# A change to a kernel

A Trainium2 kernel in raw Bass. Each change is traced through the code before it is run; then its result is given, and at the end why.

## The kernel

This version passes the check below. Parts that the changes do not touch are left out, as marked.

~~~python
from contextlib import ExitStack
import concourse.bass as bass
from concourse import mybir
from concourse.alu_op_type import AluOpType as ALU
ACT = mybir.ActivationFunctionType
AX = mybir.AxisListType
F32 = mybir.dt.float32
BF16 = mybir.dt.bfloat16
I32 = mybir.dt.int32
U16 = mybir.dt.uint16
P = 128
U = 16
# ... lines 13 to 23 left out
    def sem(self, name):
        self.sems.append(self.nc.alloc_semaphore(f"{name}_{self.number}"))
        return self.sems[-1]
# ... lines 27 to 42 left out
def tick(eng, ticks):
    eng.sem_inc(ticks, 1)
class Shapes:
    def __init__(s, n, d, edges, experts, hid0, gin_hid, hid1):
        s.N, s.D, s.E, s.X = n, d, edges, experts
        s.H0, s.HG, s.H1 = hid0, gin_hid, hid1
        s.NB = -(-n // P)
# ... lines 50 to 53 left out
        s.NT = -(-bound // U) * U
        s.R = 9
        s.NW = -(-((edges + s.NB * (2 * P - 1)) // (2 * P)) // s.R) * s.R
# ... lines 57 to 59 left out
    sb = lambda n, s, t: ctx.enter_context(nc.sbuf_tensor(n, s, t))
# ... lines 61 to 65 left out
    c.onesb = sb("onesb", [P, P], BF16)
# ... lines 67 to 94 left out
def edges(nc, sh, c, dram, src, dst, weight, x):
    NB, EP, PP, NT, D = sh.NB, sh.EP, sh.PP, sh.NT, sh.D
    FAR = float(1 << 18)
    tiles, size = (NT, sh.NW), (P, 2 * P)
    with Phase(nc) as cx:
        sb = lambda n, s, t: cx.enter_context(nc.sbuf_tensor(f"e_{n}", s, t))
        ps = lambda n, s: cx.enter_context(nc.psum_tensor(f"e_{n}", s, F32))
        sem = lambda n: cx.sem(f"e_{n}")
# ... lines 103 to 134 left out
        psB, psS, psL = ps("psB", [P, 2, 512]), ps("psS", [P, 2, 512]), ps("psL", [P, 512])
# ... lines 136 to 144 left out
        def _(s):
# ... lines 146 to 153 left out
            for z in range(2):
                s.dma_start(dram.spread[sh.E + z * P:sh.E + (z + 1) * P, :], padrow[:, :]).then_inc(stored, 16)
            s.dma_start(dram.rec[sh.E:sh.E + P, :], padrec[:, :]).then_inc(stored, 16)
            s.wait_ge(recs, 1)
            s.wait_ge(copied, 3)
            s.dma_start(dram.rec[0:sh.E, :].rearrange("(p t) f -> p (t f)", t=EP),
                        rec[0:PP, :, :].rearrange("p t f -> p (t f)")).then_inc(stored, 16)
            s.wait_ge(stored, 64)
        @block.gpsimd
        def _(g):
# ... lines 164 to 167 left out
            g.iota(ti[:, :], [[1, NT]], base=0, channel_multiplier=0).then_inc(iota_done, 1)
            def low(b):
                g.wait_ge(mid_done, b + 1)
                g.tensor_tensor(c.xs[:, b, 2, :], rest[:, b % 2, :], c.xs[:, b, 1, :], ALU.subtract).then_inc(low_done, 1)
            for b in range(NB):
# ... lines 173 to 175 left out
                g.tensor_tensor(rest[:, b % 2, :], c.xn[:, b, :], c.xs[:, b, 0, :], ALU.subtract).then_inc(rest_done, 1)
# ... lines 177 to 180 left out
        def _(v):
            n = Count()
            def after(ins):
                ins.then_inc(step, 1)
                v.wait_ge(step, n.next())
            v.memset(dk[:, EP:EP + 1], 1 << 20).then_inc(capped, 1)
            v.memset(pick[:, :], 0.0)
            after(v.memset(one[:, :], 1.0))
            v.memset(pick[:, NB - 1:NB], 1.0)
            v.scalar_tensor_tensor(rank[:, :], c.ident[:, :], -FAR, c.tri[:, :], ALU.mult, ALU.add).then_inc(made, 1)
            for k in range(2):
                if k == 0:
                    v.wait_ge(d_in, 32)
# ... lines 194 to 197 left out
                for b in range(NB):
                    v.tensor_scalar(hot(k, b), blk[0:PP, k, :], float(b), None, ALU.is_equal).then_inc(marked, 1)
# ... lines 200 to 203 left out
            after(v.tensor_tensor(offs[:, :], seen[:, :], psR[0:NB, 1, 0:EP], ALU.subtract))
# ... lines 205 to 270 left out
            for k in range(2):
                m = tiles[k]
                v.tensor_scalar(ends[:, k, 3:4], ends[:, k, 2:3], -float(size[k]), None, ALU.mult)
# ... lines 274 to 276 left out
            for k in range(2):
                m = tiles[k]
                v.tensor_scalar(col[:, k, 1, :], col[:, k, 1, :], ends[:, k, 3:4], None, ALU.add)
                v.scalar_tensor_tensor(past[:, k, 0:m], tf[0:NB, 0:m], ends[:, k, 2:3], past[:, k, 0:m], ALU.is_ge,
                                       ALU.subtract).then_inc(past_done, 1)
            for b in range(10, 18):
                nearest(b)
            def table(k):
                m = tiles[k]
                v.wait_ge(spread, k + 1)
# ... lines 287 to 296 stand in the diff
            nearest(18)
            nearest(19)
            table(1)
# ... lines 300 to 352 left out
        def _(a):
# ... lines 354 to 357 left out
            a.copy(sel[:, 1, :, :], eye).then_inc(made, 1)
            a.wait_ge(s_in, 16)
            a.copy(rec[0:PP, :, 0], sk[0:PP, :]).then_inc(copied, 1)
            a.wait_ge(d_in, 32)
            a.copy(rec[0:PP, :, 1], dk[0:PP, 0:EP]).then_inc(copied, 1)
            a.wait_ge(w_in, 16)
            a.copy(rec[0:PP, :, 2], wt[0:PP, :]).then_inc(copied, 1)
# ... lines 365 to 374 left out
            a.activation(sd[:, :], mv[:, :, 1], ACT.Sqrt, bias=c.eps[:, 0:1]).then_inc(sd_done, 1)
            a.wait_ge(shifted, 1)
            for b in range(NB + 2):
# ... lines 378 to 380 left out
                if 1 <= b <= NB:
                    a.wait_ge(norm_done, b)
                    a.copy(c.xs[:, b - 1, 0, :], c.xn[:, b - 1, :]).then_inc(hi_done, 1)
                if b >= 2:
                    a.wait_ge(rest_done, b - 1)
                    a.copy(c.xs[:, b - 2, 1, :], rest[:, b % 2, :]).then_inc(mid_done, 1)
def order_records(nc, sh, c, dram):
    NB, EP, PP = sh.NB, sh.EP, sh.PP
    with Phase(nc) as cx:
        sb = lambda n, s, t: cx.enter_context(nc.sbuf_tensor(f"or_{n}", s, t))
        block_of = sb("block", [PP, EP], I32)
# ... lines 392 to 396 left out
        at = sb("at", [PP, 1], I32)
        row = sb("row", [PP, 4], F32)
        step, placed, taken, sent, ticks = (cx.sem(n) for n in ("or_step", "or_placed", "or_taken", "or_sent", "or_ticks"))
        block = cx.enter_context(nc.Block())
        @block.vector
        def _(v):
# ... lines 403 to 408 left out
            with v.If_ne(falls, 0):
# ... lines 410 to 417 left out
                v.tensor_copy(placei[:, :], place[:, :]).then_inc(placed, 1)
        @block.gpsimd
        def _(g):
            falls = g.alloc_register("po_falls")
            g.load([falls], c.fall_count[0:1, 0:1])
            with g.If_ne(falls, 0):
                g.wait_ge(placed, 1)
                def column(t, first):
                    w = bass.ds(t, 1)
                    if not first:
                        g.wait_ge(sent, 16 * t)
                    g.tensor_copy(at[:, :], placei[:, w]).then_inc(taken, 1)
# ... lines 430 to 432 left out
                    g.indirect_dma_start(dram.rec, bass.IndirectOffsetOnAxis(ap=at[:, 0:1], axis=0), row[:, :], None,
                                         bounds_check=sh.E - 1, oob_is_err=False).then_inc(sent, 16)
                loop(g, EP, column)
                g.wait_ge(sent, 16 * EP)
# ... lines 437 to 439 left out
def spread_rows(nc, sh, c, dram, w0, b0):
    D, NB, NT, ROW = sh.D, sh.NB, sh.NT, sh.ROW
    KC, turns = D // P, NT // U
    assert turns == NB + 1
    with Phase(nc) as cx:
        sb = lambda n, s, t: cx.enter_context(nc.sbuf_tensor(n, s, t))
        ps = lambda n, s, t: cx.enter_context(nc.psum_tensor(n, s, t))
        sem = lambda n: cx.sem(n)
        ws, bias = sb("ws", [P, KC, D], F32), sb("bias0", [1, D], F32)
        xin, xT, real = sb("s_xin", [P, D], F32), sb("s_xT", [P, D], F32), sb("s_real", [P, 1], F32)
        psX, psO = ps("s_psX", [P, 512], F32), ps("s_psO", [P, 512], F32)
        w_in, picked, xturned, xT_done, down, taken = (sem(f"s_{n}") for n in ("w_in", "picked", "turned", "xT_done", "down", "taken"))
# ... lines 452 to 458 left out
        sent = [sem(f"sent{j}") for j in range(U)]
# ... lines 460 to 465 left out
        ticks = cx.sem("ticks")
        block = cx.enter_context(nc.Block())
        @block.sync
        def _(s):
            regs = [s.alloc_register(f"sp_st{j}") for j in range(U)]
            s.dma_start(ws[:, :, :], w0[0:D, :].rearrange("(k p) n -> p k n", p=P)).then_inc(w_in, 16)
            s.dma_start(bias[:, :], b0.rearrange("(o n) -> o n", o=1)).then_inc(w_in, 16)
            def turn(i, first):
                at = windows_of(nc, s, regs, c.start[0], i, sh.E)
                for j in range(U):
                    if not first:
                        s.wait_ge(key_done, U * i + j - U + 1)
                    s.dma_start(c.rec[:, bass.ds(U * i + j, 1), :],
                                dram.rec[bass.ds(at[j], P), :].rearrange("(p o) f -> p o f", o=1)).then_inc(rec_in[j], 16)
            loop(s, turns, turn)
        @block.vector
        def _(v):
            def turn(i, first):
                for j in range(U):
                    t = U * i + j
                    v.wait_ge(rec_in[j], 16 * i + 16)
                    if not first:
                        v.wait_ge(sent[j], 16 * i)
# ... lines 489 to 495 left out
            def take(i):
# ... lines 497 to 499 left out
                v.wait_ge(down, i)
# ... lines 501 to 506 left out
            v.tensor_scalar(real[:, :], c.part[:, :], float(sh.LAST), None, ALU.is_lt).then_inc(taken, 1)
# ... lines 508 to 510 left out
        def _(t):
            regs = [t.alloc_register(f"pe_b{j}") for j in range(U)]
# ... lines 513 to 528 left out
            def turn(i, first):
                for h in range(0, U, 2):
# ... lines 531 to 537 left out
                    if h == 4 and not first:
                        t.wait_ge(picked, i)
                        t.wait_ge(xT_done, i)
# ... lines 541 to 543 left out
                    if h == 10 and not first:
                        t.wait_ge(xT_done, i + 1)
# ... lines 546 to 548 left out
                        t.matmul(psO[:, 0:D], c.ones[0:1, :], bias[:, :], start=False, stop=True).then_inc(down, 1)
            t.sem_inc(xT_done, 1)
# ... lines 551 to 555 left out
        def _(a):
            def copy_pair(i, first, h):
                for j in (h, h + 1):
# ... lines 559 to 561 left out
                    a.copy(hotT[:, j, :], psH[:, j % 2, 0:P]).then_inc(hotT_done, 1)
# ... lines 563 to 568 left out
            def turn(i, first):
                for h in range(0, U, 2):
# ... lines 571 to 575 left out
                    if h == 0 and not first:
                        a.copy(xin[:, :], flat(c.xn[:, bass.ds(i - 1, 1), :])).then_inc(picked, 1)
                    if h == 6 and not first:
                        a.wait_ge(xturned, i)
                        a.copy(xT[:, :], psX[:, 0:D]).then_inc(xT_done, 1)
# ... lines 581 to 583 left out
        def _(g):
            def turn(i, first):
                for j in range(U):
                    g.wait_ge(pay_done, U * i + j + 1)
                    tick(g, ticks)
                    g.indirect_dma_start(dram.spread, bass.IndirectOffsetOnAxis(ap=place[:, j:j + 1], axis=0),
                                         pay[:, j, :], None, bounds_check=sh.E - 1, oob_is_err=False).then_inc(sent[j], 16)
            loop(g, turns, turn)
            for j in range(U):
                g.wait_ge(sent[j], 16 * turns)
def reduce_net(nc, sh, c, dram, w0):
    D, NB, ROW, R = sh.D, sh.NB, sh.ROW, sh.R
    KC, B, T = D // P, 5, 3
    turns = sh.NW // R
    with Phase(nc) as cx:
        sb = lambda n, s, t: cx.enter_context(nc.sbuf_tensor(f"r_{n}", s, t))
        ps = lambda n, s: cx.enter_context(nc.psum_tensor(f"r_{n}", s, F32))
        sem = lambda n: cx.sem(f"r_{n}")
        rows = sb("rows", [P, R, 2, ROW], F32)
# ... lines 603 to 610 left out
        (cleared, w_in, counted, keyed, ready, summed, added, picked, turned, nT_done, down, new, st_done, mv_done, sd_done,
         rs_done, normed, total) = (sem(n) for n in names)
        ticks = sem("ticks")
        bound = (sh.E + NB * (2 * P - 1)) // (2 * P)
        assert all(-(-bound * (k + 1) // NB) <= R * (k + 1) for k in range(NB)) and turns == NB
        block = cx.enter_context(nc.Block())
        def turns_of(eng, turn):
# ... lines 618 to 620 left out
            with eng.Fori(3, turns) as i:
                turn(i)
        def block_of(eng, reg, i):
            eng.load([reg], c.order[1][0:1, bass.ds(i + 1, 1)])
# ... lines 625 to 634 stand in the diff
                    s.dma_start(rows[:, j, :, :].rearrange("p o f -> p (o f)"),
                                dram.spread[bass.ds(at[j], 2 * P), :].rearrange("(p o) f -> p (o f)", o=2)).then_inc(row_in[j], 16)
                if isinstance(i, int) and i == 0:
                    s.dma_start(wn[:, :, :], w0[D:2 * D, :].rearrange("(k p) n -> p k n", p=P)).then_inc(w_in, 16)
            turns_of(s, turn)
        @block.gpsimd
        def _(g):
            reg, ahead = g.alloc_register("po_r"), g.alloc_register("po_r2")
            g.memset(c.agg[:, 10:20, 0:2 * D], 0.0).then_inc(cleared, 1)
            g.memset(c.colsum[:, :], 0.0).then_inc(total, 1)
            def keys(i, z):
                for j in range(z, z + T):
                    g.wait_ge(row_in[j], 16 * i + 16)
                if not (isinstance(i, int) and i == 0):
# ... lines 649 to 651 left out
                g.tensor_tensor(krel[:, z:z + T, :], rows[:, z:z + T, :, D], base, ALU.subtract).then_inc(keyed, 1)
# ... lines 653 to 680 left out
        def _(t):
# ... lines 682 to 695 left out
            def network(i, j):
# ... lines 697 to 704 left out
                elif j == 5:
# ... lines 706 to 709 left out
                    ins.then_inc(down, 1)
# ... lines 711 to 719 left out
        def _(a):
            ahead = a.alloc_register("ac_r2")
            nil = c.zero[:, 0:D].rearrange("p (o q) -> p o q", o=1).to_broadcast([P, 2 * (NB - 20), D])
            a.copy(c.agg[:, 20:NB, 0:2 * D].rearrange("p b (h q) -> p (b h) q", q=D), nil).then_inc(cleared, 1)
            def lift(i):
                a.wait_ge(turned, i + 1)
                a.copy(nT[:, :], psT[:, 0:D]).then_inc(nT_done, 1)
            def norm(i):
                b = block_of(a, ahead, i)
                a.wait_ge(mv_done, i)
                a.activation(sd[:, :], mv[:, 1:2], ACT.Sqrt, bias=c.eps[:, 0:1]).then_inc(sd_done, 1)
                a.wait_ge(rs_done, 2 * i)
                a.activation(flat(c.xn[:, b, :]), flat(c.x[:, b, :]), ACT.Identity, bias=shift[:, 0:1],
                             scale=rs[:, 0:1]).then_inc(normed, 1)
            lift(1)
            with a.Fori(2, turns + 1) as i:
                lift(i)
                norm(i - 1)
# ... lines 738 to 744 stand in the diff
            v.wait_ge(counted, 1)
            v.wait_ge(cleared, 3)
            def mark(i, z):
                v.wait_ge(keyed, i * (R // T) + z // T + 1)
                if not (isinstance(i, int) and i == 0):
# ... lines 750 to 753 left out
            def add(i, j):
                blk = v.snap(regs[j], min_val=0, max_val=NB - 1)
# ... lines 756 to 758 left out
                    v.wait_ge(added, R * i + j - 1)
                elif not (isinstance(i, int) and i == 0):
                    v.wait_ge(added, R * i - j)
# ... lines 762 to 768 stand in the diff
                v.wait_ge(new, i + 1)
                tick(v, ticks)
                v.bn_stats(st[:, :], x).then_inc(st_done, 1)
                v.wait_ge(st_done, i)
                tick(v, ticks)
# ... lines 774 to 779 left out
            def turn(i, last=False):
                first = isinstance(i, int) and i == 0
                if first:
                    mark(i, 0)
# ... lines 784 to 790 stand in the diff
                if not (isinstance(i, int) and i < 2):
                    finish(i - 1)
                mark(i, 2 * T)
# ... lines 794 to 802 left out
            with v.Fori(3, turns - 1) as i:
                turn(i)
            turn(turns - 1, last=True)
# ... lines 806 to 810 left out
def measure_rows(v, root, b, rows):
    v.bn_stats(flat(root.c.st[:, bass.ds(b, 1), :]), rows).then_inc(root.measured, 1)
class Root:
    def __init__(r, cx, c, sh):
        r.c, r.sh = c, sh
        r.sd = cx.enter_context(cx.nc.sbuf_tensor(f"sd_{cx.number}", [P, sh.NB], F32))
        r.measured, r.mv_done, r.sd_done = cx.sem("measured"), cx.sem("root_mv"), cx.sem("root_sd")
    def scalar(r, a):
        a.wait_ge(r.mv_done, 1)
        a.activation(r.sd[:, :], r.c.mv[:, :, 1], ACT.Sqrt, bias=r.c.eps[:, 0:1]).then_inc(r.sd_done, 1)
# ... lines 821 to 830 left out
    X = val.shape[-1]
# ... lines 832 to 841 left out
def route0(nc, sh, c, wr, br):
    D, X = sh.D, sh.X
    KC = D // P
    cap = float(-(-sh.N * 5 // (4 * X)))
    with Phase(nc) as cx:
        sb = lambda n, s, t: cx.enter_context(nc.sbuf_tensor(n, s, t))
        ps = lambda n, s, t: cx.enter_context(nc.psum_tensor(n, s, t))
        sem = lambda n: cx.sem(n)
# ... lines 850 to 855 left out
        down = sb("down", [P, 1, X], F32)
# ... lines 857 to 866 left out
        ticks = cx.sem("ticks")
        block = cx.enter_context(nc.Block())
        @block.sync
        def _(s):
            s.dma_start(wrt[:, :, :], wr.rearrange("(k p) n -> p k n", p=P)).then_inc(w_in, 16)
            s.dma_start(brt[:, :], br.partition_broadcast(P)).then_inc(w_in, 16)
# ... lines 873 to 883 left out
        def _(a):
            a.wait_ge(to_exp, 1)
            a.activation(ex[:, :], lg[:, 0, :], ACT.Exp, bias=col[:, 0:1], accum_out=col[:, 1:2]).then_inc(exp_done, 1)
            a.wait_ge(to_exp, 2)
            a.activation(ex[:, :], lg[:, 0, :], ACT.Exp, bias=col[:, 0:1], accum_out=col[:, 1:2]).then_inc(exp_done, 1)
# ... lines 889 to 927 left out
def ffn0(nc, sh, c, table, w1, b1, w2, b2, gamma, beta, eps1):
    D, NB, X, H = sh.D, sh.NB, sh.X, sh.H0
    KC, HC = D // P, H // P
    F, W = 2 * HC, 2 * P
# ... lines 932 to 934 left out
    with Phase(nc) as cx:
        sb = lambda n, s, t: cx.enter_context(nc.sbuf_tensor(f"f_{n}", s, t))
        ps = lambda n, s: cx.enter_context(nc.psum_tensor(f"f_{n}", s, F32))
        sem = lambda n: cx.sem(f"f_{n}")
# ... lines 939 to 942 left out
        xT, hT = sb("xT", [P, 2, KC, W], F32), sb("hT", [P, 2, F, W], F32)
# ... lines 944 to 950 left out
        w1_in, w2_in, g_in, eps_in, w2_done, b2_done, turned, xT_done, up, act, down = (sem(n) for n in names)
# ... lines 952 to 957 left out
        def _(sp):
            regs = [sp.alloc_register(f"sp_e{q}") for q in range(2)]
            sp.load(regs, c.expert[0:1, 0:2])
            e = [bass.ds(sp.snap(r, min_val=0, max_val=X - 1), 1) for r in regs]
            with nc.allow_non_contiguous_dma(reason="a few hundred biases"):
# ... lines 963 to 967 left out
                for q in range(2):
                    sp.dma_start(w2t[:, q * HC:(q + 1) * HC, :],
                                 w2[e[q], :, :].rearrange("o (h p) n -> p (o h) n", p=P)).then_inc(w2_in, 16)
                    sp.dma_start(b2t[:, q, :], b2[e[q], :].rearrange("o n -> (o n)").partition_broadcast(P)).then_inc(w2_in, 16)
            sp.dma_start(g_t[:, :], gamma.partition_broadcast(P)).then_inc(g_in, 16)
            sp.dma_start(be_t[:, 0, :], beta.partition_broadcast(P)).then_inc(g_in, 16)
            sp.dma_start(scale[:, 0:1], eps1.partition_broadcast(P)).then_inc(eps_in, 16)
            for lo, hi in groups:
                sp.wait_ge(normed, 2 * hi)
                sp.dma_start(table[lo * P:hi * P, :].rearrange("(b p) d -> p b d", p=P), c.agg[:, lo:hi, 0:D]).then_inc(stored, 16)
# ... lines 978 to 1033 left out
        def _(a):
            def copy(z):
                w = (groups[z][1] - groups[z][0]) * P
                a.wait_ge(turned, z + 1)
                if z >= 2:
                    a.wait_ge(up, banks * (z - 1))
                a.copy(xT[:, z % 2, :, 0:w], psT[:, :, 0:w]).then_inc(xT_done, 1)
            def gelu(z):
# ... lines 1042 to 1044 left out
                for q in range(banks):
                    a.wait_ge(up, banks * z + q + 1)
                    for h in (2 * q, 2 * q + 1):
                        ins = a.activation(hT[:, z % 2, h, 0:w], psH[:, q, (h % 2) * W:(h % 2) * W + w], ACT.Gelu,
                                           bias=b1t[:, h:h + 1])
# ... lines 1050 to 1147 left out
        sb = lambda n, s, t: cx.enter_context(nc.sbuf_tensor(f"{name}_{n}", s, t))
        sem = lambda n: cx.sem(f"{name}_{n}")
        m.c, m.sh, m.table, m.F, m.sums = c, sh, table, F, sums
        m.H, m.B = U // 2, 4
        m.turns = sh.NT // U
        m.rows = sb("grows", [P, U, F], F32)
# ... lines 1154 to 1162 left out
        m.ticks = sem("ticks")
# ... lines 1164 to 1205 left out
def gather_gin1(nc, sh, c, table, table2, w1a, b1a, w1b, b1b, w2a, eps2):
    D, NB, H = sh.D, sh.NB, sh.HG
    KC, HC = D // P, H // P
    with Phase(nc) as cx:
        sb = lambda n, s, t: cx.enter_context(nc.sbuf_tensor(f"g1_{n}", s, t))
        ps = lambda n, s: cx.enter_context(nc.psum_tensor(f"g1_{n}", s, F32))
        sem = lambda n: cx.sem(f"g1_{n}")
# ... lines 1213 to 1222 left out
        turned, xT_done, up1, act1, up2, act2 = (sem(n) for n in ("turned", "xT_done", "up1", "act1", "up2", "act2"))
        down, out_done, kept, stored = (sem(n) for n in ("down", "out_done", "kept", "stored"))
        block = cx.enter_context(nc.Block())
        @block.sync
        def _(s):
            reg = s.alloc_register("sp_g1")
# ... lines 1229 to 1301 left out
        def _(a):
            reg = a.alloc_register("ac_g1")
            a.wait_ge(w_in, 80)
            a.wait_ge(scaled, 1)
            def network(i):
# ... lines 1307 to 1309 left out
                a.copy(xin[:, :], flat(c.xn[:, bass.ds(blk, 1), :])).then_inc(picked, 1)
                a.wait_ge(turned, i - 1)
                a.copy(xT[:, :], psT[:, 0:D]).then_inc(xT_done, 1)
# ... lines 1313 to 1320 left out
                a.wait_ge(down, i - 1)
                if not (isinstance(i, int) and i == 2):
                    a.wait_ge(stored, 16 * i - 32)
                a.copy(out[:, :], psO[:, :]).then_inc(out_done, 1)
# ... lines 1325 to 1329 left out
        def _(v):
            regs = [v.alloc_register(f"ve_g1_{j}") for j in range(U)]
# ... lines 1332 to 1335 left out
def gather_sums(v, m, regs, after=None, late=None):
# ... lines 1337 to 1361 left out
def gather_gin2(nc, sh, c, table, b2a, w2b, b2b):
    D, NB, H = sh.D, sh.NB, sh.HG
    HC = H // P
    with Phase(nc) as cx:
        sb = lambda n, s, t: cx.enter_context(nc.sbuf_tensor(f"g2_{n}", s, t))
        ps = lambda n, s: cx.enter_context(nc.psum_tensor(f"g2_{n}", s, F32))
        sem = lambda n: cx.sem(f"g2_{n}")
        m = Gather(nc, cx, c, sh, "g2", table, H, c.agg)
        w, bh, bo = sb("w", [P, HC, D], F32), sb("bh", [P, HC], F32), sb("bo", [P, D], F32)
        hin, hT = sb("hin", [P, H], F32), sb("hT", [P, H], F32)
        psT, psO = ps("psT", [P, 512]), ps("psO", [P, 512])
        names = ("w_in", "picked", "turned", "act", "down", "taken", "step")
        w_in, picked, turned, act, down, taken, step = (sem(n) for n in names)
# ... lines 1375 to 1377 left out
        def _(s):
            with nc.allow_non_contiguous_dma(reason="a few hundred biases"):
                s.dma_start(w[:, :, :], w2b.rearrange("(k p) n -> p k n", p=P)).then_inc(w_in, 16)
                s.dma_start(bh[:, :], b2a.rearrange("(h p) -> p h", p=P)).then_inc(w_in, 16)
                s.dma_start(bo[:, :], b2b.partition_broadcast(P)).then_inc(w_in, 16)
# ... lines 1383 to 1386 left out
        def _(t):
# ... lines 1388 to 1397 left out
            def last(i, z):
# ... lines 1399 to 1403 left out
                if z:
                    ins.then_inc(down, 1)
# ... lines 1406 to 1419 left out
        def _(a):
            reg = a.alloc_register("ac_g2")
            a.wait_ge(w_in, 48)
            def network(i):
# ... lines 1424 to 1426 left out
                a.copy(hin[:, :], flat(c.agg[:, bass.ds(blk, 1), :])).then_inc(picked, 1)
                a.wait_ge(turned, i - 1)
                if not (isinstance(i, int) and i == 2):
                    a.wait_ge(down, i - 2)
# ... lines 1431 to 1438 left out
        def _(v):
            regs = [v.alloc_register(f"ve_g2_{j}") for j in range(U)]
            reg = v.alloc_register("ve_g2")
            def after(i):
# ... lines 1443 to 1445 left out
                v.wait_ge(down, i - 1)
# ... lines 1447 to 1452 left out
            gather_sums(v, m, regs, after, lambda: v.wait_ge(w_in, 48))
            root.vector(v)
def gate1(nc, sh, c, dram, wg, bg, eb1, eb2, ew1):
    D, NB, X, MT = sh.D, sh.NB, sh.X, sh.MT
    KC, G = D // P, 5
    with Phase(nc) as cx:
        sb = lambda n, s, t: cx.enter_context(nc.sbuf_tensor(n, s, t))
        ps = lambda n, s, t: cx.enter_context(nc.psum_tensor(n, s, t))
        sem = lambda n: cx.sem(n)
# ... lines 1462 to 1466 left out
        S = [P, NB, X]
        lg, cop, key = sb("x_lg", S, F32), sb("x_cop", S, F32), sb("x_key", S, F32)
        hot = [sb(f"x_hot{q}", S, F32) for q in range(2)]
        down = sb("x_down", S, F32)
# ... lines 1471 to 1476 left out
        nti = sb("x_nti", [P, X], I32)
        place = sb("x_place", [P, 2, NB, 1], F32)
        placei = sb("x_placei", [P, 2, NB], I32)
# ... lines 1480 to 1484 left out
        owner = sb("x_owner", [P, MT], F32)
        spare = sb("x_spare", [P, 1], F32)
        num = sb("x_num", [P, NB], F32)
# ... lines 1488 to 1504 stand in the diff
        @block.sync
# ... lines 1506 to 1512 stand in the diff
                s.wait_ge(norm, z + G)
                s.dma_start(dram.tok[z * P:(z + G) * P, :].rearrange("(b p) d -> p b d", p=P),
# ... lines 1515 to 1526 stand in the diff
                    s.dma_start(c.eb1[:, e, :], eb1[e, :].rearrange("(f p) -> p f", p=P)).then_inc(e_in, 16)
            s.wait_ge(e_in, 32 * X)
        @block.gpsimd
# ... lines 1530 to 1538 left out
        def _(t):
# ... lines 1540 to 1542 left out
            def turn(b, j):
                t.wait_ge(copied, b + 1)
                t.wait_ge(xT_done, b + 1)
# ... lines 1546 to 1548 left out
            def mult(b, j):
                t.wait_ge(xT_done, b + 3)
# ... lines 1551 to 1568 left out
                for b in range(NB):
                    ins = t.matmul(psI[:, 0:2 * MT], lanes[:, q, b, :], slots[:, q, b, :, :].rearrange("p o m -> p (o m)"),
                                   start=(q == 0 and b == 0), stop=(q == 1 and b == NB - 1))
            ins.then_inc(owned, 1)
# ... lines 1573 to 1582 stand in the diff
                a.copy(xT[:, j, :], psT[:, j, 0:D]).then_inc(xT_done, 1)
            pairs(a, NB, one)
            a.wait_ge(to_exp, 1)
            a.activation(wts[:, :, 1], tmp[:, :, 0], ACT.Exp).then_inc(exp_done, 1)
        @block.vector
        def _(v):
            n = Count()
            def after(ins):
# ... lines 1591 to 1600 stand in the diff
            for e in range(X):
                v.memset(down[:, :, e:e + 1], float(X - e))
            after(v.tensor_scalar(valid[:, :], num[:, :], float(sh.N), None, ALU.is_le))
            with v.Fori(0, NB) as b:
                w = bass.ds(b, 1)
                v.tensor_scalar(flat(pay[:, w, :]), flat(c.x[:, w, :]), c.mv[:, w, 0], c.rs[:, w],
                                ALU.subtract, ALU.mult).then_inc(norm, 1)
# ... lines 1608 to 1613 left out
            top_two(v, after, lg[:, :, :], [h[:, :, :] for h in hot], key[:, :, :], tmp[:, :, :], best[:, :, :],
                    down[:, :, :], cop[:, :, :])
# ... lines 1616 to 1663 left out
            v.tensor_copy(c.tok_w[:, :], psI[:, MT:2 * MT])
# ... lines 1665 to 1668 left out
def experts1(nc, sh, c, dram, ew2, out):
    D, X, H, MT = sh.D, sh.X, sh.H1, sh.MT
    KC, HC = D // P, H // P
    R = 4
    with Phase(nc) as cx:
        sb = lambda n, s, t: cx.enter_context(nc.sbuf_tensor(n, s, t))
        ps = lambda n, s, t: cx.enter_context(nc.psum_tensor(n, s, t))
        sem = lambda n: cx.sem(n)
        rows = sb("e_rows", [P, R, D], F32)
# ... lines 1678 to 1692 stand in the diff
            for j in range(R):
                body(j, j, j == 0)
            with eng.Fori(1, MT // R - 1) as i:
# ... lines 1696 to 1699 left out
        def pairs_before(n, j):
            return 16 * (n // 2) if isinstance(n, int) else 8 * (n - j) + 16 * (j // 2)
        @block.sync
        def _(s):
            for e in range(X):
                s.dma_start(c.e2[:, e, :, :], ew2[e, :, :].rearrange("(h p) n -> p h n", p=P)).then_inc(e_in, 16)
            s.wait_ge(final, 2)
            s.dma_start(out.rearrange("n d -> (n d)").rearrange("(p f) -> p f", p=P),
                        dram.acc[0:sh.N, :].rearrange("n d -> (n d)").rearrange("(p f) -> p f", p=P)).then_inc(final, 16)
            s.wait_ge(final, 18)
        @block.tensor
        def _(t):
            regs = [t.alloc_register(f"pe_e{k}") for k in range(R + 1)]
            expert = lambda k: t.snap(regs[k], min_val=0, max_val=X - 1)
            def turn(n, j):
                t.wait_ge(row_in[j], 16 * (n // R) + 16 if isinstance(n, int) else 4 * (n - j) + 16)
                if not (isinstance(n, int) and n == 0):
                    t.wait_ge(xT_done, n)
                for k in range(KC):
                    ins = t.transpose(psX[:, k * P:(k + 1) * P], rows[:, j, k * P:(k + 1) * P], c.ident[:, :])
                ins.then_inc(xturn, 1)
            def first_product(n, j):
                t.wait_ge(xT_done, n + 1)
                t.wait_ge(w1_done, n + 1)
                for q in range(2):
                    if not (isinstance(n, int) and n == 0):
# ... lines 1726 to 1730 left out
                                           xT[:, j % 2, k * P:(k + 1) * P], start=(k == 0), stop=(k == KC - 1))
                    ins.then_inc(up, 1)
            def second_product(n, j, e):
# ... lines 1734 to 1748 stand in the diff
                if first:
                    turn(0, 0)
                first_product(n, j)
                if not (isinstance(n, int) and n == MT - 1):
# ... lines 1753 to 1758 left out
        def _(a):
            reg = a.alloc_register("ac_e")
            def copy(n, j):
                a.wait_ge(xturn, n + 1)
                if not (isinstance(n, int) and n < 2):
                    a.wait_ge(up, 2 * n - 2)
                a.copy(xT[:, j % 2, :], psX[:, 0:D]).then_inc(xT_done, 1)
            def tile(n, j, first):
                if first:
                    copy(0, 0)
                a.load([reg], c.tile_expert[0:1, bass.ds(n + 1, 1)])
                e = a.snap(reg, min_val=0, max_val=X - 1)
                if not (isinstance(n, int) and n < 2):
                    a.wait_ge(down, n - 1)
                for q in range(2):
                    a.wait_ge(up, 2 * n + q + 1)
                    for f in range(4 * q, 4 * q + 4):
                        ins = a.activation(hT[:, j % 2, f * P:(f + 1) * P], psH[:, q, (f % 4) * P:(f % 4 + 1) * P],
                                           ACT.Gelu, bias=c.eb1[:, bass.ds(e, 1), f])
                    ins.then_inc(act, 1)
                if not (isinstance(n, int) and n == MT - 1):
                    copy(n + 1, j + 1)
# ... lines 1781 to 1787 stand in the diff
                if not (isinstance(n, int) and n < 2):
                    v.wait_ge(up, 2 * n - 2)
                    tick(v, ticks)
# ... lines 1791 to 1800 stand in the diff
                    stage(0, 0)
                    stage(1, 1)
                if not (isinstance(n, int) and n >= MT - 2):
# ... lines 1804 to 1807 left out
        def _(g):
            def fetch(n):
                if n >= R:
                    g.wait_ge(xturn, n - R + 1)
                g.indirect_dma_start(rows[:, n % R, :], None, dram.tok,
# ... lines 1813 to 1815 left out
            for n in range(MT):
                g.wait_ge(y_done, n + 1)
                if n:
                    g.wait_ge(sent[1 - n % 2], 16 * ((n + 1) // 2))
                g.indirect_dma_start(dram.acc, bass.IndirectOffsetOnAxis(ap=c.tok_to[:, n:n + 1], axis=0), y[:, n % 2, :],
                                     None, bounds_check=(sh.NB + 1) * P - 1, oob_is_err=True,
                                     compute_op=ALU.add).then_inc(sent[n % 2], 16)
                if n + R < MT:
                    fetch(n + R)
            for j in range(2):
                g.wait_ge(sent[j], 8 * MT)
            g.sem_inc(final, 2)
class Names:
    pass
def program(nc, x, src, dst, weight, gw, gb, wr, br, f1, fb1, f2, fb2, gamma, beta, w1a, b1a, w1b, b1b, w2a, b2a,
            w2b, b2b, eps1, eps2, wg, bg, ew1, eb1, ew2, eb2, out):
    sh = Shapes(x.shape[0], x.shape[1], src.shape[0], wr.shape[1], f1.shape[2], w1a.shape[1], ew1.shape[2])
    c, dram = Names(), Names()
    def scratch(name, shape, dt):
        return nc.dram_tensor(name, shape, dt, kind="Internal").ap()
    dram.rec = scratch("records", [sh.E + P, 4], F32)
    dram.spread = scratch("spread_rows", [sh.E + 2 * P, sh.ROW], F32)
    dram.tok = scratch("tokens", [sh.NB * P, sh.D], F32)
# ... lines 1839 to 1845 stand in the diff
        c.x = sb("x", [P, sh.NB, sh.D], F32)
        c.mv = sb("mv_x", [P, sh.NB, 2], F32)
        c.st = sb("st_x", [P, sh.NB, 6], F32)
        c.rs = sb("rs_x", [P, sh.NB], F32)
        c.gate = sb("gate0", [P, 2], F32)
        c.expert = sb("expert0", [P, 2], I32)
        c.colsum = sb("colsum", [P, sh.D], F32)
        c.tile_expert = sb("tile_expert", [P, 1 + sh.MT], I32)
        c.tok_at = sb("token_from", [P, sh.MT], I32)
        c.tok_to = sb("token_to", [P, sh.MT], I32)
        c.tok_w = sb("token_weight", [P, sh.MT], F32)
        with ExitStack() as low:
            sl = lambda n, s, t: low.enter_context(nc.sbuf_tensor(n, s, t))
# ... lines 1859 to 1867 stand in the diff
                c.krel = sw("krel", [P, sh.NT], F32)
                c.rec = sw("rec_w", [P, sh.NT, 4], F32)
                with nc.sbuf_tensor("xs", [P, sh.NB, 3, sh.D], BF16) as xs:
                    c.xs = xs
                    with ExitStack() as early:
                        se = lambda n, s, t: early.enter_context(nc.sbuf_tensor(n, s, t))
                        c.edge_rec = se("edge_rec", [P, sh.EP, 4], F32)
                        c.fall_count = se("fall_count", [P, 1], I32)
                        c.before_dst = se("before_dst", [P, sh.NB], F32)
                        edges(nc, sh, c, dram, src, dst, weight, x)
                        order_records(nc, sh, c, dram)
                    spread_rows(nc, sh, c, dram, gw, gb)
                c.agg = sw("agg", [P, sh.NB, sh.HG], F32)
                reduce_net(nc, sh, c, dram, gw)
                route0(nc, sh, c, wr, br)
# ... lines 1883 to 1889 stand in the diff
        c.e2 = sb("e2", [P, sh.X, sh.H1 // P, sh.D], F32)
        experts1(nc, sh, c, dram, ew2, out)
_INS = ['x', 'src', 'dst', 'edge_weight', 'L0_gnn_weight', 'L0_gnn_bias', 'L0_ffn_Wr', 'L0_ffn_br', 'L0_ffn_W1',
# ... lines 1893 to 1910 left out
~~~

## The check

Each version is built for the chip and then run in the instruction-level simulator with its race detector on. The run must end, and the outputs must be finite and agree with the reference within bounds. A version can fail by a data race, a semaphore race, a deadlock, NaN or inf, wrong values, a read of memory that it has not written, or a refusal by the build. The simulator fills memory that was never written with NaN and refuses most reads of bytes that still belong to an earlier tile.

## Change 1, to the kernel above

~~~diff
--- before.py
+++ after.py
@@ -287,10 +287,17 @@
                 v.scalar_tensor_tensor(startf[:, k, 0:m], tf[:, 0:m], float(size[k]), psS[:, k, 0:m], ALU.mult,
                                        ALU.add).then_inc(begun, 1)
                 v.tensor_scalar(c.base[k][:, :], psB[:, k, 0:m], 128.0, None, ALU.mult)
-                v.tensor_copy(c.blkno[k][:, :], psB[:, k, 0:m])
                 v.tensor_copy(c.order[k][:, 2:], psB[:, k, m:m + NB])
+                if k == 0:
+                    blkno, start = c.blkno[0][:, :], c.start[0][:, :]
+                else:
+                    rows = lambda tab: tab.rearrange("p (t u) -> p t u", u=U)
+                    blkno, start = (rows(tab[1][:, :])[:, :, 0:sh.R] for tab in (c.blkno, c.start))
+                    v.tensor_copy(rows(c.blkno[1][:, :])[:, 1:NB, sh.R], psB[:, 1, m:m + NB - 1])
+                turns = lambda tab: tab if k == 0 else tab.rearrange("p (t r) -> p t r", r=sh.R)
+                v.tensor_copy(blkno, turns(psB[:, k, 0:m]))
                 v.wait_ge(begun, k + 1)
-                v.tensor_scalar(c.start[k][:, :], startf[:, k, 0:m], float(sh.E), None, ALU.min)
+                v.tensor_scalar(start, turns(startf[:, k, 0:m]), float(sh.E), None, ALU.min)
             table(0)
             after(v.tensor_tensor(lenf[:, :], psL[:, 0:NT], startf[:, 0, :], ALU.subtract))
             v.tensor_scalar(c.skip[:, :], lenf[:, :], c.part[:, 0:1], BIG, ALU.is_le, ALU.mult)
@@ -625,10 +632,10 @@
             return bass.ds(eng.snap(reg, min_val=0, max_val=NB - 1), 1)
         @block.sync
         def _(s):
-            regs = [s.alloc_register(f"sp_r{j}") for j in range(R)]
+            regs = [s.alloc_register(f"sp_r{j}") for j in range(U)]
             def turn(i):
-                s.load(regs, c.start[1][0:1, bass.ds(i * R, R)])
-                at = [s.snap(r, min_val=0, max_val=sh.E) for r in regs]
+                s.load(regs, c.start[1][0:1, bass.ds(i * U, U)])
+                at = [s.snap(r, min_val=0, max_val=sh.E) for r in regs[0:R]]
                 for j in range(R):
                     if not (isinstance(i, int) and i == 0):
                         s.wait_ge(summed, R * i + j - R + 1)
@@ -738,7 +745,7 @@
             norm(turns)
         @block.vector
         def _(v):
-            regs = [v.alloc_register(f"ve_r{j}") for j in range(R)]
+            regs = [v.alloc_register(f"ve_r{j}") for j in range(U)]
             reg = v.alloc_register("ve_rb")
             v.memset(c.agg[:, 0:10, 0:2 * D], 0.0).then_inc(cleared, 1)
             v.tensor_copy(psK[:, 0:P], c.row[:, :]).then_inc(counted, 1)
@@ -762,7 +769,10 @@
                 a = flat(c.agg[:, bass.ds(blk, 1), h * D:(h + 1) * D])
                 v.tensor_tensor(a, psA[:, j % B, 0:D], a, ALU.add).then_inc(added, 1)
             def measure(i):
-                b = block_of(v, reg, i)
+                if isinstance(i, int) and i == turns:
+                    b = block_of(v, reg, i)
+                else:
+                    b = bass.ds(v.snap(regs[R], min_val=0, max_val=NB - 1), 1)
                 x = flat(c.x[:, b, :])
                 v.wait_ge(down, i)
                 v.tensor_tensor(x, psO[:, 0:D], x, ALU.add).then_inc(new, 1)
@@ -784,7 +794,7 @@
                 if not first:
                     for j in range(R - T, R):
                         add(i - 1, j)
-                v.load(regs, c.blkno[1][0:1, bass.ds(i * R, R)])
+                v.load(regs, c.blkno[1][0:1, bass.ds(i * U, U)])
                 mark(i, T)
                 for j in range(T):
                     add(i, j)
@@ -1488,17 +1498,15 @@
         numi = sb("x_numi", [P, NB], I32)
         tno, tni = sb("x_tno", [P, MT], F32), sb("x_tni", [P, MT], I32)
         eno = sb("x_eno", [P, MT], F32)
-        bpart = sb("x_bpart", [sh.X, 3, D], BF16)
-        brest = sb("x_brest", [sh.X, 2, D], F32)
         psT = ps("x_psT", [P, 2, 512], F32)
         psG = ps("x_psG", [P, 2, 512], F32)
         psR = ps("x_psR", [P, 512], F32)
         psW = ps("x_psW", [P, 512], F32)
         psI = ps("x_psI", [P, 512], F32)
         names = ("x_w_in", "x_b_in", "x_copied", "x_turned", "x_xT", "x_lgd", "x_added", "x_norm", "x_step", "x_marked",
-                 "x_ranked", "x_to_exp", "x_exp", "x_iota", "x_placed", "x_sent", "x_stored", "x_bsplit", "x_bout")
+                 "x_ranked", "x_to_exp", "x_exp", "x_iota", "x_placed", "x_sent", "x_stored")
         (w_in, b_in, copied, turned, xT_done, lg_done, added, norm, step, marked, ranked, to_exp, exp_done, iota_done,
-         placed, sent, stored, bsplit, bout) = (sem(n) for n in names)
+         placed, sent, stored) = (sem(n) for n in names)
         e_in = sem("x_e_in")
         laned, owned = sem("x_laned"), sem("x_owned")
         block = cx.enter_context(nc.Block())
@@ -1506,7 +1514,6 @@
         def _(s):
             s.dma_start(wgt[:, :, :], wg.rearrange("(k p) n -> p k n", p=P)).then_inc(w_in, 16)
             s.dma_start(bgt[:, :], bg.partition_broadcast(P)).then_inc(w_in, 16)
-            s.dma_start(brest[:, 0, :], eb2).then_inc(b_in, 16)
             s.dma_start(dram.acc[0:NB * P, :].rearrange("(b p) d -> p b d", p=P), c.x[:, :, :]).then_inc(stored, 16)
             s.dma_start(dram.acc[NB * P:(NB + 1) * P, :], c.zero[:, 0:D]).then_inc(stored, 16)
             for z in range(0, NB, G):
@@ -1515,12 +1522,8 @@
                             pay[:, z:z + G, :]).then_inc(stored, 16)
             for e in range(X):
                 s.dma_start(c.e1[:, e, :, :], ew1[e, :, :].rearrange("(k p) n -> p k n", p=P)).then_inc(e_in, 16)
-            s.wait_ge(bsplit, 5)
-            s.dma_start(dram.bias.rearrange("q e n -> e q n"), bpart[:, :, :]).then_inc(bout, 16)
-            s.wait_ge(bout, 16)
-            for q in range(3):
-                s.dma_start(c.eb[q:q + 1, :], dram.bias[q:q + 1, :, :].rearrange("q e n -> q (e n)")).then_inc(bout, 16)
-            s.wait_ge(bout, 64)
+            s.dma_start(c.eb[:, :], eb2.rearrange("e n -> (e n)").partition_broadcast(P)).then_inc(b_in, 16)
+            s.wait_ge(b_in, 16)
             s.wait_ge(stored, 32 + 16 * (NB // G))
             with nc.allow_non_contiguous_dma(reason="the biases as columns"):
                 for e in range(X):
@@ -1573,10 +1576,6 @@
         @block.scalar
         def _(a):
             a.sem_inc(xT_done, 2)
-            a.wait_ge(b_in, 16)
-            a.copy(bpart[:, 0, :], brest[:, 0, :]).then_inc(bsplit, 1)
-            a.wait_ge(bsplit, 2)
-            a.copy(bpart[:, 1, :], brest[:, 1, :]).then_inc(bsplit, 1)
             def one(b, j):
                 a.wait_ge(turned, b + 3)
                 a.wait_ge(lg_done, b + 1)
@@ -1591,10 +1590,6 @@
                 ins.then_inc(step, 1)
                 v.wait_ge(step, n.next())
             v.sem_inc(added, 2)
-            v.wait_ge(bsplit, 1)
-            v.tensor_tensor(brest[:, 1, :], brest[:, 0, :], bpart[:, 0, :], ALU.subtract).then_inc(bsplit, 1)
-            v.wait_ge(bsplit, 3)
-            v.tensor_tensor(bpart[:, 2, :], brest[:, 1, :], bpart[:, 1, :], ALU.subtract).then_inc(bsplit, 2)
             v.wait_ge(iota_done, 2)
             v.tensor_copy(tno[:, :], tni[:, :])
             after(v.tensor_copy(num[:, :], numi[:, :]))
@@ -1678,15 +1673,15 @@
         xT = sb("e_xT", [P, 2, D], F32)
         w1 = sb("e_w1", [P, 2, KC, H], F32)
         hT = sb("e_hT", [P, 2, H], F32)
-        y = sb("e_y", [P, 2, D], F32)
+        y, yb = sb("e_y", [P, 2, D], F32), sb("e_yb", [P, 2, D], F32)
         psX = ps("e_psX", [P, 512], F32)
         psH = ps("e_psH", [P, 2, 512], F32)
         psY = ps("e_psY", [P, 2, 512], F32)
         e_in = sem("e_in")
         row_in = [sem(f"e_row_in{j}") for j in range(R)]
         sent = [sem(f"e_sent{j}") for j in range(2)]
-        names = ("e_xturn", "e_xT_done", "e_up", "e_act", "e_w1_done", "e_down", "e_y", "e_final")
-        xturn, xT_done, up, act, w1_done, down, y_done, final = (sem(n) for n in names)
+        names = ("e_xturn", "e_xT_done", "e_up", "e_act", "e_w1_done", "e_down", "e_biased", "e_y", "e_final")
+        xturn, xT_done, up, act, w1_done, down, biased, y_done, final = (sem(n) for n in names)
         ticks = cx.sem("ticks")
         block = cx.enter_context(nc.Block())
         def tiles(eng, body):
@@ -1734,15 +1729,14 @@
                 if isinstance(n, int) and n == 0:
                     t.wait_ge(e_in, 16 * X)
                 if not (isinstance(n, int) and n < 2):
-                    t.wait_ge(y_done, n - 1)
+                    t.wait_ge(biased, n - 1)
                 for q in range(2):
                     t.wait_ge(act, 2 * n + q + 1)
                     for k in range(4):
                         f = 4 * q + k
-                        t.matmul(psY[:, j % 2, 0:D], hT[:, j % 2, f * P:(f + 1) * P], c.e2[:, bass.ds(e, 1), f, :],
-                                 start=(f == 0), stop=False)
-                b = c.eb[:, bass.ds(e * D, D)]
-                t.matmul(psY[:, j % 2, 0:D], c.onesb[0:3, :], b, start=False, stop=True).then_inc(down, 1)
+                        ins = t.matmul(psY[:, j % 2, 0:D], hT[:, j % 2, f * P:(f + 1) * P], c.e2[:, bass.ds(e, 1), f, :],
+                                   start=(f == 0), stop=(f == HC - 1))
+                ins.then_inc(down, 1)
             def tile(n, j, first):
                 if j == 0:
                     t.load(regs, c.tile_expert[0:1, bass.ds(n, R + 1)])
@@ -1781,7 +1775,7 @@
             tiles(a, tile)
         @block.vector
         def _(v):
-            ahead = v.alloc_register("ve_ahead")
+            ahead, own = v.alloc_register("ve_ahead"), v.alloc_register("ve_own")
             def stage(n, j):
                 v.load([ahead], c.tile_expert[0:1, bass.ds(n + 1, 1)])
                 e = v.snap(ahead, min_val=0, max_val=X - 1)
@@ -1791,10 +1785,15 @@
                 v.tensor_copy(w1[:, j % 2, :, :].rearrange("p k h -> p (k h)"),
                               c.e1[:, bass.ds(e, 1), :, :].rearrange("p o k h -> p (o k h)")).then_inc(w1_done, 1)
             def finish(n, j):
+                v.load([own], c.tile_expert[0:1, bass.ds(n + 1, 1)])
+                e = v.snap(own, min_val=0, max_val=X - 1)
+                v.wait_ge(down, n + 1)
+                tick(v, ticks)
+                v.tensor_tensor(yb[:, j % 2, :], psY[:, j % 2, 0:D], c.eb[:, bass.ds(e * D, D)], ALU.add).then_inc(biased, 1)
                 if not (isinstance(n, int) and n < 2):
                     v.wait_ge(sent[j % 2], pairs_before(n, j))
-                v.wait_ge(down, n + 1)
-                v.tensor_scalar(y[:, j % 2, :], psY[:, j % 2, 0:D], c.tok_w[:, bass.ds(n, 1)], None,
+                v.wait_ge(biased, n + 1)
+                v.tensor_scalar(y[:, j % 2, :], yb[:, j % 2, :], c.tok_w[:, bass.ds(n, 1)], None,
                                 ALU.mult).then_inc(y_done, 1)
             def tile(n, j, first):
                 if first:
@@ -1839,7 +1838,6 @@
     dram.t1 = scratch("table1", [sh.NB * P, sh.D], F32)
     dram.t2 = scratch("table2", [sh.NB * P, sh.HG], F32)
     dram.acc = scratch("sums", [(sh.NB + 1) * P, sh.D], F32)
-    dram.bias = scratch("bias_parts", [3, sh.X, sh.D], BF16)
     with ExitStack() as ctx:
         sb = lambda n, s, t: ctx.enter_context(nc.sbuf_tensor(n, s, t))
         constants(nc, sh, c, ctx)
@@ -1859,9 +1857,9 @@
             c.xn = sl("xn", [P, sh.NB, sh.D], F32)
             with ExitStack() as windows:
                 sw = lambda n, s, t: windows.enter_context(nc.sbuf_tensor(n, s, t))
-                c.start = [sw(f"start{k}", [P, n], I32) for k, n in enumerate((sh.NT, sh.NW))]
+                c.start = [sw(f"start{k}", [P, n], I32) for k, n in enumerate((sh.NT, sh.NB * U))]
                 c.base = [sw(f"base{k}", [P, n], F32) for k, n in enumerate((sh.NT, sh.NW))]
-                c.blkno = [sw(f"blkno{k}", [P, n], I32) for k, n in enumerate((sh.NT, sh.NW))]
+                c.blkno = [sw(f"blkno{k}", [P, n], I32) for k, n in enumerate((sh.NT, sh.NB * U))]
                 c.order = [sw(f"order{k}", [P, sh.NB + 2], I32) for k in range(2)]
                 c.skip = sw("skip", [P, sh.NT], F32)
                 c.idx = sw("idx_w", [P, sh.NT], I32)
@@ -1883,7 +1881,7 @@
                 ffn0(nc, sh, c, dram.t1, f1, fb1, f2, fb2, gamma, beta, eps1)
                 gather_gin1(nc, sh, c, dram.t1, dram.t2, w1a, b1a, w1b, b1b, w2a, eps2)
                 gather_gin2(nc, sh, c, dram.t2, b2a, w2b, b2b)
-        c.eb = sb("eb", [3, sh.X * sh.D], BF16)
+        c.eb = sb("eb", [P, sh.X * sh.D], F32)
         c.eb1 = sb("eb1", [P, sh.X, sh.H1 // P], F32)
         c.e1 = sb("e1", [P, sh.X, sh.D // P, sh.H1], F32)
         gate1(nc, sh, c, dram, wg, bg, eb1, eb2, ew1)
~~~

### Trace

1. Hunks in order.
- `edges.table(k)`: for k = 1, `c.start[1]` and `c.blkno[1]` are written through a (t, 16) view, columns 0..8. Column 9 of rows 1..NB-1 takes block order from `psB[:, 1, m:...]`.
- `reduce_net` sync: 16 registers, load at `i * U`, first nine snapped.
- `reduce_net` vector: 16 registers; `measure` takes `regs[R]` unless i is the integer `turns`; load at `i * U`.
- `gate1`: `bpart`, `brest`, `bsplit`, `bout` removed. `c.eb` is filled by one broadcast DMA on `b_in`.
- `experts1`: new `yb` and `biased`; the bias matmul becomes a vector add.
- `program`: `dram.bias` removed; `c.start[1]`, `c.blkno[1]` become [P, NB*16] I32; `c.eb` becomes [P, X*D] F32.

2. Sizes. `gate1` uses G = 5 over NB, `reduce_net` uses blocks 20..NB, and `NT = 16*(NB+1)` because of `assert turns == NB + 1`. `psB[:, 0, m:m + NB]` must fit in 512, so 17*NB + 16 <= 512. NB = 25 satisfies these: NT = 416, NW = 225, since `turns == NB` with R = 9. The new tables have 400 columns.

3. Do views and shapes match? `rows` turns 400 columns into [P, 25, 16], and `[:, :, 0:9]` is [P, 25, 9]. `turns` turns psB's 225 columns into [P, 25, 9], and likewise `startf`. Window 9i+j therefore lands at 16i+j. The consumer `c.start[1][0:1, bass.ds(i * U, U)]` starts at 16i: trip 0 reads 0..15, trip 12 reads 192..207, trip 24 reads 384..399. The last stays inside 400. Operands remain at one partition step in dim 0 with two free dims. The PSUM source is a single tensor input on the vector engine, which the Trainium skill's PSUM page permits. The `begun` wait still stands before `startf` is read.

4. Is the block in column 9 the one that `block_of` gave? `c.order[k][:, 2:]` takes psB from m, and `block_of(i)` reads order column i+1, that is psB[m+i-1]. The copy puts psB[m..m+23] in rows 1..24, so row i holds psB[m+i-1]. Values agree for i = 1, 12 and 24. For i = 25 there is no row, and `i == turns` keeps the old load.

5. Are the registers of row i live when `measure(i)` runs? `add(i - 1, j)` for j = 6..8 precedes the load, so the old row is used up first. `measure(i)` waits for `down >= i`. The call itself is in left-out lines. The scalar side starts with `lift(1)` and `norm(1)`, so a first measure of 1 is consistent; row 0's empty column 9 then has no consumer. A call placed before the load would fetch the preceding block, but no printed line shows one. The load sits early in the turn, ahead of `mark(i, T)` and `finish(i - 1)`.

6. What of columns never written? `c.start[1]` columns 9..15 of every row and `c.blkno[1]` columns 10..15 (plus row 0 column 9) have no printed writer, yet both loads fetch 16 words. The bytes are I32 words going into registers. Sync snaps only `regs[0:R]`; vector uses `regs[j]` for j < 9 and `regs[R]`. The surplus registers reach no address or arithmetic. NaN fill is thus fetched and dropped. Whether the register load itself is refused as an unwritten read is not settled by the code; this stays the main doubt. The tables are first in `windows`, before the scratch of `edges` and of the phases after it, so bytes of an earlier phase are a lesser concern.

7. Register count: sync grows 9 to 16 in one phase, vector likewise, and `own` is added. Vector already allocates 16 in each gather. The Trainium skill does not say what the limit is; it cannot be computed here.

8. `gate1` waits. Removed: scalar `b_in`, all `bsplit`, `bout`. Each guarded only `brest`, `bpart`, `dram.bias` or `c.eb`. `stored` still gets two 16s and NB//G 16s, matching `32 + 16 * (NB // G)`; the eb DMA uses `b_in`, and its wait of 16 is met by that single DMA. The Trainium skill's DMA page says the full 16 means all data landed. The phase then ends before `experts1` reads `c.eb`. The DMA source, a flattened row under `partition_broadcast(P)`, repeats only the source, which is allowed. Column e*D + n on each partition is eb2[e, n].

9. `experts1` PSUM. The bias matmul carried the stop and `down`; now f = HC-1 carries `stop`, and f reaches 7, so with HC = 8 it fires. `ins` after the loops is that last matmul, so `down` counts once per tile. Start on f = 0 still clears the bank's `has_written` bits. For tile 2, tensor waits `biased >= 1`: tile 0's add has read psY bank 0. For n = 12 it waits 11, that is tile 10, same parity. For MT-1 it waits MT-2, tile MT-3. Hence no write meets a read in a bank.

10. `yb`. Tile n's add writes `yb[:, j % 2]`, and `wait_ge(biased, n + 1)` sits before the scaling reads it; that closes the same-engine read after write, which the vector page calls unsafe without a semaphore. Does the add overwrite `yb` before tile n-2's scaling read it? Tile n-1's `biased >= n` wait has passed by then, for an add queued after that scaling on a strict FIFO engine. Only vector increments `biased`, by one each time.

11. `y` reuse: the `sent` wait moved after the add but still precedes the `y` write. GpSimd still waits `y_done >= n + 1`. No cycle is likely: the add's own wait is for `down`, and `down` needs, among others, `biased` two tiles back.

12. Expert index: `finish` loads `tile_expert` column n+1, as `stage` and scalar do for the same tile. Last is MT, inside 1 + MT. `own` differs from `ahead`, so stage's interleaved load does not disturb it. The add has one PSUM and one SBUF input, both starting at partition 0. Arithmetic is now (hT·e2 + b) * weight in fp32, as close as the three-part sum.

13. Space. `c.eb` doubles per partition, `yb` adds 2*D*4 bytes, the tables add 1400 bytes. X and D are not printed, so no total can be formed.

14. Weighing: the riskiest access is the 16-word load over partly unwritten rows, closed by `regs[0:R]` and by the column-9 copy feeding `regs[R]`. No race, lost count or wrong index was found. The expectation is a pass; an unwritten-read refusal, register limits and space are the residual risks.

Verdict before the run: it passes the check (chance of passing: 66 in 100).

### Result

The version read memory that it had not written, or went out of bounds.

~~~text
RuntimeError: Attempt to read data for sbuf tensor start1 (id: 31) accessed memory that's partially uninitialized
~~~

## Trying a fix

Step 6 left open whether the load itself is refused; it is. `start1` is `c.start[1]`: `s.load` fetches 16 columns while columns 9 to 15 have no writer. `c.blkno[1]` has the same gap in columns 10 to 15 and row 0's column 9. Writing them in `table(1)` keeps the full-row loads.

~~~diff
--- before.py
+++ after.py
@@ -294,5 +294,7 @@
                     rows = lambda tab: tab.rearrange("p (t u) -> p t u", u=U)
                     blkno, start = (rows(tab[1][:, :])[:, :, 0:sh.R] for tab in (c.blkno, c.start))
-                    v.tensor_copy(rows(c.blkno[1][:, :])[:, 1:NB, sh.R], psB[:, 1, m:m + NB - 1])
+                    v.memset(rows(c.start[1][:, :])[:, :, sh.R:U], 0)
+                    v.memset(rows(c.blkno[1][:, :])[:, :, sh.R + 1:U], 0)
+                    v.tensor_copy(rows(c.blkno[1][:, :])[:, :, sh.R], psB[:, 1, m - 1:m + NB - 1])
                 turns = lambda tab: tab if k == 0 else tab.rearrange("p (t r) -> p t r", r=sh.R)
                 v.tensor_copy(blkno, turns(psB[:, k, 0:m]))
~~~

Each row of both tables now has all 16 words written: 9 + 7 in `start1`, 9 + 1 + 6 in `blkno1`. The writes touch disjoint columns, so no new order between them is needed. Row 0's column 9 takes the last window's block, which nothing should use. No space is added, and the build already took the registers. The remaining risk is a later fault in the unseen call of `measure` or in the `yb` pipeline, neither yet reached. Chance of passing: 77 in 100.

The patched version passed the check.

The run confirms that writing the surplus columns clears the refusal, and that no later fault stood behind it in this check (the patched version was not run on a chip). For the check the patch cures the fault; it keeps the full-row loads and gives up no part of the change. By the printed lines the added words reach no address and no result, so on a chip the patch should change no output; what it mends is the unwritten read that the check refuses. The two memsets and the widened copy were not tried apart. Another place to mend, not tried here, is the loads: nine words from `c.start[1]`, ten from `c.blkno[1]`, with row 0's column 9 still to be written.

## Why change 1 failed

The deciding rule is in the check's text: a version can fail by a read of memory that it has not written, and the register load here is such a read, whatever becomes of the value. Before the change each load took `R` words at stride `R`, from tables whose columns were all written, so loaded and written words coincided.

The code snaps only `regs[0:R]` on sync, and the vector's printed uses are `regs[j]` for windows and `regs[R]` for `measure`. By those lines the padding reaches no address, so a chip should be unharmed (not run).

On a chip. Only the checker objects to this; by the code and the pages no harm to the result on a chip follows (not run).

The trace in hindsight. Step 6 found the gap, then called refusal "not settled by the code" and counted the fill as "fetched and dropped". The check as printed settles it: the read happens in `s.load`, before any `snap`.

Step 14 repeated the error: `regs[0:R]` limits what is used, not what is read. Step 3 tested the load only against the length 400, not against the written columns.

The counts hold on recount: with NB = 25, 25 × 16 = 400 columns, so 175 extra columns in each of two tables, 1400 bytes. The `biased` reasoning in steps 9 and 10 shows no fault, and the patched version keeps those lines and passes.

To carry over. When a table's rows are padded so that one register load takes a whole row, compare the columns loaded with the columns written; this check refuses an unwritten word at the load even if its register is never used.
